# A change to a kernel

A Trainium2 kernel in raw Bass. Each change is traced through the code before it is run; then its result is given, and at the end why.

## The inputs

The reference program's inputs, by name, type and shape:

~~~text
x: float32 [8192, 128]
adj: int32 [8192, 8192]
L1_gnn_W: float32 [128, 128]
L1_gnn_a: float32 [256, 1]
L2_gnn_W: float32 [128, 128]
L2_gnn_a: float32 [256, 1]
L3_gnn_W: float32 [128, 128]
L3_gnn_a: float32 [256]
~~~

## The kernel

This version passes the check below. Parts that the changes do not touch are left out, as marked.

~~~python
from contextlib import ExitStack
import concourse.bass as bass
from concourse import mybir
F32 = mybir.dt.float32
BF16 = mybir.dt.bfloat16
FP8 = mybir.dt.float8e4
I32 = mybir.dt.int32
U32 = mybir.dt.uint32
U8 = mybir.dt.uint8
U16 = mybir.dt.uint16
ALU = mybir.AluOpType
ACT = mybir.ActivationFunctionType
AXX = mybir.AxisListType.X
P = 128
N = 8192
F = 128
T = N // P
WORD = 16
WPG = P // WORD
COLS = 2 * WPG
NW = N // WORD
EXPONENT = 0x7F800000
# ... lines 23 to 30 left out
SRT = (SLOTS + 7) // 8 * 8
CI = 512
NC = N // CI
TC = CI // P
TRB = 8
# ... lines 36 to 42 stand in the diff
TINY = 1e-30
QJ = T // 4
SPREAD_AT = 51
THETA_AT = 60
RATIO_AT = 8
CHAIN = 5
WR = 8
# ... lines 50 to 55 left out
def hold(eng, sem, value):
    eng.wait_ge(sem, value)
    if not isinstance(value, int):
        eng.sem_inc(SPARE[0], 1)
# ... lines 60 to 74 left out
class Steps:
    def __init__(self, eng, sem, base=0):
        self.eng, self.sem, self.base, self.n = eng, sem, base, 0
    def did(self, ins):
        self.n += 1
        ins.then_inc(self.sem, 1)
    def settle(self):
        if self.base + self.n > 0:
            self.eng.wait_ge(self.sem, self.base + self.n)
# ... lines 84 to 86 left out
class Tally:
    def __init__(self, eng, sem, start=0):
        self.eng, self.sem, self.n = eng, sem, 0
# ... lines 90 to 94 left out
    def did(self, ins):
        self.n += 1
        ins.then_inc(self.sem, 1)
    def settle(self):
        n, self.n = self.n, 0
        self.wait(n)
    def do(self, ins):
        self.did(ins)
        self.settle()
def neighbour_max(nc, x, adj, mask_t, x_ext, nm, deg, consts):
    ident_b, ident, powers, code_no, firsts, found, due = consts
    with ExitStack() as ctx:
        sb = lambda n, s, d: ctx.enter_context(nc.sbuf_tensor(n, s, d))
        sem = SEMS[0]
        adjb = sb("adjb", [P, PIECES, PW], I32)
        stage = sb("stage", [P, 2, T, CI], FP8)
        lone = sb("lone", [P, 2, 2, CI], FP8)
        top = sb("top", [P, 2, CI], F32)
        merged = sb("merged", [P, CI], F32)
# ... lines 114 to 119 stand in the diff
        many_high = sb("many_high", [P, DEEP - 1, MORE], F32)
        srt = sb("srt", [P, SRT], F32)
        bit = sb("bit", [P, SRT], I32)
        base = sb("base", [P, SRT], I32)
        pad = sb("pad", [P, SRT], F32)
        junk = sb("junk", [P, T], F32)
        idx = sb("idx", [P, 2, SRT], U32)
        need = sb("need", [P, 2, 4], BF16)
        need_i = sb("need_i", [1, 2, 4], I32)
        missed = sb("missed", [P, 1], F32)
        missed_all = sb("missed_all", [P, 1], F32)
# ... lines 131 to 141 stand in the diff
        x_in = sem("x_in")
        x_copied = sem("x_copied")
        split = sem("split")
        low_ready = sem("low_ready")
        low_in = sem("low_in")
        adj_in = [sem(f"adj_in{h}") for h in range(PIECES)]
        transposed = sem("transposed")
# ... lines 149 to 155 stand in the diff
        need_summed = sem("need_summed")
# ... lines 157 to 165 stand in the diff
        idx_ready = sem("idx_ready")
        upper_free = sem("upper_free")
        lower_free = sem("lower_free")
        rest_free = sem("rest_free")
        gathered = sem("gathered")
        blanked = sem("blanked")
        rest_ready = sem("rest_ready")
        missed_ready = sem("missed_ready")
        missed_shared = sem("missed_shared")
        flag_ready = sem("flag_ready")
        fb_adj = sem("fb_adj")
        fb_adj_used = sem("fb_adj_used")
# ... lines 178 to 183 stand in the diff
        xb = stage[:, 0, :, :].rearrange("p a b -> p (a b)").bitcast(F32)[:, 0:FJ * F]
        fb_rows = stage[:, 1, :, :].rearrange("p a b -> p (a b)").bitcast(I32)
        tmp = adjb[:, :, :].rearrange("p h n -> p (h n)").bitcast(F32)[:, 0:FJ * F]
        @block.sync
        def _(sp):
# ... lines 189 to 191 left out
            with sp.Fori(1, T) as t:
                for h in range(PIECES):
                    hold(sp, transposed, (t - 1) * 8 + (h + 1) * HT)
                    sp.dma_start(adjb[:, h, :], adj[bass.ds(t * P, P), h * PW:(h + 1) * PW]).then_inc(adj_in[h], 16)
            sp.wait_ge(flag_ready, 1)
            more = sp.value_load(flag[0:1, 0:1], min_val=0, max_val=1)
            with sp.If(more != 0):
                with sp.Fori(0, T) as t:
                    hold(sp, fb_adj_used, t + 1)
                    sp.dma_start(fb_rows, adj[bass.ds(t * P, P), :]).then_inc(fb_adj, 16)
                    with sp.Fori(0, N // FJ) as s:
                        hold(sp, fb_step, (t * (N // FJ) + s) * 3 + 1)
                        sp.dma_start(
                            xb, x[bass.ds(s * FJ, FJ), :].rearrange("j f -> (j f)").partition_broadcast(P),
                        ).then_inc(fb_x, 16)
        @block.gpsimd
        def _(pool):
            pool.dma_start(x_ext[0:N, :], x).then_inc(x_copied, 16)
            pool.wait_ge(low_ready, 1)
            pool.dma_start(x_ext[N:N + 1, :], top[0:1, 0, 0:F]).then_inc(low_in, 16)
# ... lines 212 to 215 left out
            pool.sem_inc(blanked, 1)
            for free in (upper_free, lower_free, rest_free):
                pool.sem_inc(free, 1)
            def gather(k, first, number, done):
                for s in range(first, first + number):
                    pool.indirect_dma_start(ring[:, s, :], None, x_ext,
                                            bass.IndirectOffsetOnAxis(ap=idx[:, k, s:s + 1], axis=0)).then_inc(done, 16)
            def report():
                extra.wait(0)
                blanks.wait(0)
                pool.sem_inc(rest_ready, 1)
            def tile(t, k):
# ... lines 228 to 236 left out
                hold(pool, need_in, t + 1)
# ... lines 238 to 248 left out
            report()
            pool.wait_ge(missed_ready, 1)
            nc.gpsimd.partition_all_reduce(missed_all[:, :], missed[:, :], P, bass.bass_isa.ReduceOp.max).then_inc(missed_shared, 1)
        @block.scalar
        def _(act):
# ... lines 254 to 275 stand in the diff
                                  stage[:, q, :, :].rearrange("p a b -> p (a b)").bitcast(U8)).then_inc(stage_out[q], 16)
            def quad_of(it, q):
                return it * 2 + q
            for k in range(TC):
                phase(k, 0, k, needs=k >= 2, pairs=(-8, {8}) if k == TC - 1 else None, quad=0)
            for k in range(TC):
                phase(TC + k, 1, k, pairs=(8 * k, set(range(1, 9))), quad=0)
            for it in range(1, NC // 2):
                for q in range(2):
                    for k in range(TC):
                        phase((it * 2 + q) * TC + k, q, k, pairs=((it * 2 + q - 1) * 32 + 8 * k, set(range(1, 9))), quad=it)
            for k in range(TC):
                phase(T + k, 0, k, turn=False, needs=k < 2, pairs=((NC - 1) * 32 + 8 * k, set(range(1, 9 if k < TC - 1 else 8))))
            for q in range(2):
                act.wait_ge(stage_out[q], (NC // 2 + 1) * 16)
        @block.tensor
        def _(pe):
            pe.wait_ge(split, 5)
            def turn(t, e):
                if e % HT == 0:
                    hold(pe, adj_in[e // HT], (t + 1) * 16)
                pe.wait_ge(evacuated, t * 8 + e + 1)
                for i in range(TRB):
# ... lines 299 to 368 stand in the diff
                phase(TC + k, 1, k, quad=0, tops=False)
            for it in range(1, NC // 2):
                for q in range(2):
                    for k in range(TC):
                        phase((it * 2 + q) * TC + k, q, k, quad=it * 2 + q - 1)
            for k in range(TC):
                phase(T + k, 0, k, turns=False, needs=k < 2, quad=NC - 1)
# ... lines 376 to 383 stand in the diff
            nc.vector.memset(top[0:1, 0, 0:F], -BIG).then_inc(low_ready, 1)
            steps.do(nc.vector.memset(ones[:, :], 1.0))
            steps.do(nc.vector.memset(need[:, :, :], 0.0))
            dve.wait_ge(x_in, 16)
            for k in range(3):
                nc.vector.tensor_copy(xs[:, k, :, :], nm[:, :, :]).then_inc(split, 1)
                dve.wait_ge(split, 2 * k + 1)
                if k < 2:
# ... lines 392 to 403 stand in the diff
                                               in1=ring[:, second:second + number, :], op=ALU.max)
            def into(s, first, second):
                tree.settle()
# ... lines 407 to 418 stand in the diff
                h = HALF
                tops = tops and quad is not None and k == 0
                def bits(ap):
# ... lines 422 to 428 stand in the diff
                    merge(quad - 1)
# ... lines 430 to 445 stand in the diff
                if extracts:
                    steps.settle()
                    steps.did(nc.vector.scalar_tensor_tensor(out=by_group(high)[:, :, 1:WPG], in0=before, scalar=0.0, in1=by_group(high)[:, :, 1:WPG],
                                                             op0=ALU.is_equal, op1=ALU.mult))
                if finishes:
                    tree.did(larger(0, 0, 1, 1))
                if extracts:
                    side.settle()
                    side.did(nc.vector.tensor_reduce(due[:, bass.ds(s, 1)], junk[:, :], axis=AXX, op=ALU.add))
                step(1)
# ... lines 456 to 466 stand in the diff
                if extracts:
                    steps.settle()
# ... lines 469 to 478 stand in the diff
                    tree.did(larger(h, h, h + h // 2, h // 2))
                if extracts:
                    steps.settle()
                    steps.did(nc.vector.tensor_tensor(out=bits(y), in0=bits(y), in1=many_no[:, :], op=ALU.bitwise_xor))
                if finishes:
                    tree.did(larger(h, h, h + h // 4, h // 4))
                for d in range(DEEP - 1):
                    if extracts:
                        steps.settle()
                        steps.did(nc.vector.tensor_scalar(bits(many_high[:, d, :]), bits(y), EXPONENT, None, ALU.bitwise_and))
# ... lines 489 to 494 left out
                    if extracts:
                        steps.settle()
                        if d + 1 < DEEP - 1:
                            steps.did(nc.vector.tensor_tensor(out=y, in0=y, in1=many_high[:, d, :], op=ALU.subtract))
                        side.did(nc.vector.tensor_tensor(out=bits(keys[:, NW + d * MORE:NW + (d + 1) * MORE]), in0=bits(many_high[:, d, :]), in1=many_no[:, :], op=ALU.bitwise_or))
                if finishes:
                    tree.settle()
                    hold(dve, lower_free, old + 2)
                    into(old, None, h).then_inc(rest_free, 1)
                if extracts:
                    side.settle()
# ... lines 506 to 508 left out
                for r in range(1, SRT // 8):
                    if extracts:
                        steps.settle()
                        steps.did(nc.vector.match_replace(out=keys[:, :], in_to_replace=srt[:, 8 * r - 8:8 * r], in_values=keys[:, :], imm_value=0.0))
                        steps.settle()
                        steps.did(nc.vector.max(out=srt[:, 8 * r:8 * r + 8], in_=keys[:, :]))
                    step(5 + r)
                if extracts:
                    steps.settle()
                    steps.did(nc.vector.tensor_scalar(pad[:, :], srt[:, :], 1.0, None, ALU.is_ge))
                    steps.did(nc.vector.tensor_scalar(bit[:, :], bits(srt[:, :]), 23, None, ALU.logical_shift_right))
                    steps.did(nc.vector.tensor_scalar(base[:, :], bits(srt[:, :]), NW - 1, 4, ALU.bitwise_and, ALU.logical_shift_left))
                    steps.settle()
                    steps.did(nc.vector.tensor_tensor(out=base[:, :], in0=base[:, :], in1=bit[:, :], op=ALU.add))
                    nc.vector.tensor_copy(need[:, (k + 1) % 2, 0:GROUPS - SURE], pad[:, FIRST[SURE]:FIRST[-1] + 1:SIZES[SURE]]).then_inc(need_made, 1)
                    side.did(nc.vector.tensor_reduce(found[:, bass.ds(s, 1)], pad[:, 0:SLOTS], axis=AXX, op=ALU.add))
                    steps.settle()
                    side.settle()
                    steps.do(nc.vector.scalar_tensor_tensor(out=pad[:, :], in0=base[:, :], scalar=-127.0 - N, in1=pad[:, :], op0=ALU.add, op1=ALU.mult))
                    nc.vector.tensor_scalar(idx[:, (k + 1) % 2, :], pad[:, :], float(N), None, ALU.add).then_inc(idx_ready, 1)
            for t in range(1, TC):
                phase(t, t, finishes=t >= 3)
            for k in range(TC):
                phase(TC + k, k, quad=0, tops=False)
            for quad in range(2, NC):
                for k in range(TC):
                    phase(quad * TC + k, k, quad=quad - 1)
            for k in range(TC):
                phase(T + k, k, extracts=k < 1, finishes=k < 3, quad=NC - 1)
            dve.wait_ge(lower_free, T + 1)
# ... lines 539 to 545 stand in the diff
            steps.do(nc.vector.scalar_tensor_tensor(out=lowest[:, :], in0=lowest[:, :], scalar=0.0, in1=deg[:, :], op0=ALU.is_le, op1=ALU.mult))
            steps.do(nc.vector.tensor_scalar(lowest[:, :], lowest[:, :], 1.0, None, ALU.min))
            steps.do(nc.vector.tensor_tensor(out=due[:, :], in0=due[:, :], in1=lowest[:, :], op=ALU.max))
            nc.vector.tensor_reduce(missed[:, :], due[:, :], axis=AXX, op=ALU.max).then_inc(missed_ready, 1)
            dve.wait_ge(missed_shared, 1)
            nc.vector.tensor_copy(flag[:, :], missed_all[:, :]).then_inc(flag_ready, 1)
            dve.wait_ge(flag_ready, 1)
            for q in range(2):
                dve.wait_ge(stage_out[q], (NC // 2 + 1) * 16)
            more = dve.value_load(flag[0:1, 0:1], min_val=0, max_val=1)
            with dve.If(more != 0):
                dve.sem_inc(fb_adj_used, 1)
                dve.sem_inc(fb_step, 1)
                chunks = N // FJ
                with dve.Fori(0, T) as t:
# ... lines 561 to 563 left out
                    nc.vector.tensor_scalar(lim, lim, -1.0, BIG, ALU.add, ALU.mult).then_inc(nm_done, 1)
                    nc.vector.memset(ring[:, 0, :], -BIG).then_inc(nm_done, 1)
                    hold(dve, nm_done, t * 3 + 3)
                    with dve.Fori(0, chunks) as s:
                        n = (t * chunks + s) * 3 + 1
                        hold(dve, fb_x, (t * chunks + s + 1) * 16)
                        nc.vector.tensor_tensor(
                            out=tmp.rearrange("p (j f) -> p j f", f=F), in0=xb.rearrange("p (j f) -> p j f", f=F),
                            in1=lim[:, bass.ds(s * FJ, FJ)].unsqueeze(2).to_broadcast([P, FJ, F]), op=ALU.min).then_inc(fb_step, 1)
                        hold(dve, fb_step, n + 1)
                        nc.vector.tensor_reduce(ring[:, 1, :], tmp.rearrange("p (j f) -> p f j", f=F), axis=AXX, op=ALU.max).then_inc(fb_step, 1)
# ... lines 575 to 577 left out
                    nc.vector.tensor_copy(nm[:, bass.ds(t, 1), :].rearrange("p o f -> p (o f)"), ring[:, 0, :]).then_inc(fb_adj_used, 1)
                    hold(dve, fb_adj_used, t + 2)
def first_norm(nc, x, X, deg, has, stats):
    with ExitStack() as ctx:
        sem = SEMS[0]
        bn = ctx.enter_context(nc.sbuf_tensor("bn0", [P, T, 6], F32))
# ... lines 584 to 602 left out
def normalise(nc, dve, act_sqrt, sqrt_done, s, X, stats, rstd):
    s.do(nc.vector.tensor_scalar(rstd[:, :], stats[:, :, 1], EPS, None, ALU.add))
    dve.sem_inc(act_sqrt, 1)
# ... lines 606 to 609 left out
def attention_layer(nc, layer, W, a_src, a_dst, mask_t, X, has, stats, rstd, ident, lastrow, nhd, dest):
    cut = layer == 1
    with ExitStack() as ctx:
        sb = lambda n, s, d: ctx.enter_context(nc.sbuf_tensor(f"{n}_{layer}", s, d))
        names = [0]
        def sem(n):
            names[0] += 1
            return SEMS[0](f"{n}_{layer}")
        XT = sb("XT", [P, N], F32)
        GX = sb("GX", [P, T, F], F32)
# ... lines 620 to 645 left out
        banks = [ctx.enter_context(nc.psum_tensor(f"bank{i}_{layer}", [P, 512], F32)) for i in range(8)]
        with ExitStack() as pctx:
# ... lines 648 to 666 left out
            def _(pool):
                pool.wait_ge(dm_sb, 1)
                nc.gpsimd.partition_all_reduce(D[:, 0:1 + cut], dm[:, 0:1 + cut], P, bass.bass_isa.ReduceOp.max).then_inc(d_all, 1)
            @block.tensor
            def _(pe):
                pe.wait_ge(w_in, 48)
                nc.tensor.transpose(banks[4][:, 0:P], Wn[:, :], ident[:, :]).then_inc(wt_ps, 1)
# ... lines 674 to 679 left out
                for g in range(NG):
                    if g >= 4:
                        pe.wait_ge(ev, g - 3)
                    for k in range(4):
                        last = nc.tensor.transpose(banks[g % 4][:, k * P:(k + 1) * P], X[:, 4 * g + k, :], ident[:, :])
                    last.then_inc(tr, 1)
                pe.wait_ge(u_sb, 2)
                pe.wait_ge(ev, NG)
                for t in range(T):
                    last = nc.tensor.matmul(banks[6][:, 3 * t:3 * t + 3], XT[:, t * P:(t + 1) * P], U3[:, :], start=True, stop=True)
                last.then_inc(sd_ps, 1)
# ... lines 691 to 694 left out
            def _(act):
                act.wait_ge(act_sqrt, 1)
                nc.scalar.activation(rstd[:, :], rstd[:, :], ACT.Sqrt).then_inc(sqrt_done, 1)
                for g in range(NG):
                    act.wait_ge(tr, g + 1)
                    nc.scalar.activation(XT[:, g * CI:(g + 1) * CI], banks[g % 4][:, :], ACT.Copy).then_inc(ev, 1)
# ... lines 701 to 707 left out
            def _(dve):
                s = Steps(dve, step)
                if not cut:
                    s.do(nc.vector.tensor_tensor(out=cm[:, :], in0=ident[:, :], in1=lastrow[:, :], op=ALU.subtract))
                    dve.sem_inc(cm_sb, 1)
                normalise(nc, dve, act_sqrt, sqrt_done, s, X, stats, rstd)
                dve.sem_inc(x_ready, 1)
# ... lines 715 to 732 left out
                nc.vector.tensor_reduce(dm[:, 0:1], sdh[:, :, 1], axis=AXX, op=ALU.max).then_inc(dm_sb, 1)
# ... lines 734 to 739 left out
                dve.sem_inc(nb_sb, 1)
                if not cut:
                    s.do(nc.vector.tensor_reduce(zc[:, :], XT[:, :], axis=AXX, op=ALU.add))
                    s.do(nc.vector.tensor_scalar(zc[:, :], zc[:, :], 1.0 / N, None, ALU.mult))
                    dve.sem_inc(mean_sb, 1)
# ... lines 745 to 854 left out
        if cut:
            @block.gpsimd
            def _(pool):
                chain_steps = Tally(pool, chain)
                def next_parts(c):
                    nc.gpsimd.tensor_copy(now[:, :, :], colparts[:, bass.ds(c * TC, TC), :]).then_inc(now_made, 1)
                next_parts(0)
                def chunk(c, b):
# ... lines 863 to 874 left out
                    nc.gpsimd.tensor_copy(xt[:, :], XT[:, bass.ds(c * CI, CI)]).then_inc(xt_made, 1)
# ... lines 876 to 878 left out
        else:
            @block.gpsimd
            def _(pool):
                def load(c, b):
                    pool.dma_start(nhc[0:1, b, :], nhd[:, bass.ds(c * CI, CI)]).then_inc(nh_in[b], 16)
# ... lines 884 to 890 left out
        def _(pe):
            def row_terms(c):
                if cut and (not isinstance(c, int) or c > 0):
                    hold(pe, th_done, c)
                nc.tensor.matmul(row_bank[:, :], Urep[:, :], XT[:, bass.ds(c * CI, CI)], start=True, stop=True).then_inc(z_ps, 1)
            def turn_parts(c):
# ... lines 897 to 899 left out
                for k in range(TC):
                    last = nc.tensor.transpose(parts_ps[:, k * P:(k + 1) * P], now[:, k, :], ident16[:, :])
                last.then_inc(parts_turned, 1)
            def post(c, b):
# ... lines 904 to 909 left out
                for k in range(TC):
# ... lines 911 to 913 left out
                    if cut:
                        nc.tensor.matmul(hb[0][:, k * F:(k + 1) * F], lhs, Wn[:, :], start=True, stop=True)
                        last = nc.tensor.matmul(xw[:, k * F:(k + 1) * F], xt[:, k * P:(k + 1) * P], Wn[:, :], start=True, stop=True)
                    else:
                        nc.tensor.matmul(out[:, o:o + F + 1], lhs, Wa[:, :], start=True, stop=False)
                        last = nc.tensor.matmul(out[:, o:o + F + 1], nhc[0:1, b, k * P:(k + 1) * P], mrow[0:1, :], start=False, stop=True)
                last.then_inc(post_ps, 1)
# ... lines 921 to 929 left out
            def denominators(c, b, j):
                for d in range(2):
                    g_in_order.wait()
                for d in range(2):
                    at = 64 * d
                    nc.tensor.matmul(banks[4][at:at + 8, :], dest["kg"][:, j + d, :], above[:, (j + d) % AR, :],
                                     start=(j == 0), stop=(j == T - 2), skip_group_check=True)
                    last = nc.tensor.matmul(banks[4][at + 32:at + 40, :], dest["km"][:, j + d, :], m[:, b, j + d, :],
                                            start=(j == 0), stop=(j == T - 2), skip_group_check=True)
                last.then_inc(g_used, 2)
# ... lines 940 to 947 left out
            def turn_sums(c):
# ... lines 949 to 951 left out
                for k in range(TC):
                    last = nc.tensor.matmul(den_ps[:, 3 * k:3 * k + 3], den7[:, k * P:(k + 1) * P], dest["sel"][:, :, 0], start=True, stop=True)
                last.then_inc(den_turned, 1)
            def turn_limits(c):
                hold(pe, limit_made, c + 1)
                hold(pe, z_made, c + 1)
                for k in range(TC):
                    last = nc.tensor.transpose(theta_ps[:, k * P:(k + 1) * P], limit[:, k:k + 1].to_broadcast([P, P]), ident[:, :])
                last.then_inc(theta_turned, 1)
            def chunk(c, b, first, last_chunk=False):
# ... lines 962 to 972 left out
                for j in range(T):
# ... lines 974 to 988 left out
                    last = nc.tensor.matmul(acc[b][:, :], GX[:, j, :], w[:, j % WR, :], start=(j == 0), stop=(j == T - 1))
                    last.then_inc(w_used, 1)
            w_in_order = Tally(pe, w_made)
            g_in_order = Tally(pe, g_made, 2) if cut else None
            if cut:
                pe.sem_inc(g_made, 2)
            chunks(pe, chunk, post, True)
        @block.scalar
        def _(act):
            def take(c, b):
                hold(act, w_used, WR + (c + 1) * T)
                hold(act, num_used, c + 1)
                nc.scalar.activation(num[:, :], acc[b][:, :], ACT.Copy).then_inc(num_ready, 1)
# ... lines 1002 to 1004 left out
            def chunk(c, b, first):
                hold(act, q_used, c + 1)
                hold(act, z_ps, c + 1)
                nc.scalar.activation(z[:, b, :], banks[7][:, :], ACT.Relu, bias=D[:, 0:1]).then_inc(z_made, 1)
# ... lines 1009 to 1013 left out
            def row_values(c, b):
                hold(act, parts_turned, c + 1)
                nc.scalar.activation(parts[0:3, :], parts_ps[:, :], ACT.Copy).then_inc(parts_made, 1)
                hold(act, q_used, c + 1)
                hold(act, z_ps, c + 1)
                nc.scalar.activation(qb[:, b, :], row_bank[:, :], ACT.Relu, bias=D[:, 0:1]).then_inc(z_made, 1)
                hold(act, z_made, c + 1)
                nc.scalar.activation(qb[:, b, :], qb[:, b, :], ACT.Exp, scale=-0.8).then_inc(q_ready, 1)
            def take_xw(c):
                hold(act, post_ps, c + 1)
                nc.scalar.activation(hp[:, :, :].rearrange("p k f -> p (k f)"), xw[:, :], ACT.Copy).then_inc(xw_made, 1)
            def limits(c, b, expo_of=None):
                for j in range(T):
# ... lines 1027 to 1032 left out
                    nc.scalar.activation(above[:, j % AR, :], lift_ps[j % 2][:, :], ACT.Sigmoid, bias=offset[:, j:j + 1], saturate=False).then_inc(g_made, 1)
                hold(act, g_used, AR + (c + 1) * T)
                nc.scalar.activation(den7[:, :], banks[4][:, :], ACT.Copy).then_inc(den_sb, 1)
                hold(act, den_turned, c + 1)
                hold(act, ratio_made, c + 1)
                nc.scalar.activation(den3[:, :, :].rearrange("p k n -> p (k n)"), den_ps, ACT.Copy).then_inc(den_taken, 1)
# ... lines 1039 to 1043 left out
                nc.scalar.activation(theta[:, b, :], theta_ps[:, :], ACT.Copy).then_inc(th_done, 1)
# ... lines 1045 to 1055 left out
            if cut:
                act.sem_inc(g_used, AR)
# ... lines 1058 to 1072 left out
        def _(dve):
            dve.sem_inc(post_used, 1)
            dve.sem_inc(num_used, 1)
            dve.sem_inc(w_used, WR)
            if cut:
                dve.sem_inc(ratio_made, 1)
            dve.sem_inc(q_used, 2)
# ... lines 1080 to 1093 left out
            def post(c, b):
                hold(dve, post_ps, c + 1)
                if not cut:
                    dve.sem_inc(num_used, 1)
# ... lines 1098 to 1114 left out
                dve.sem_inc(post_used, 1)
                nc.vector.tensor_scalar(ex, hp[:, :, :], 0.0, None, ALU.min).then_inc(mn_done, 1)
            def post_rest(c, b):
# ... lines 1118 to 1122 left out
                if cut:
                    dve.sem_inc(num_used, 1)
                for k in range(TC):
                    last = nc.vector.bn_stats(bn[:, k, :], X[:, bass.ds(c * TC + k, 1), :].rearrange("p o f -> p (o f)"))
                s.do(last)
                for k in range(TC):
                    last = nc.vector.bn_aggr(mv[:, k, :], bn[:, k, :])
                s.do(last)
                s.do(nc.vector.tensor_copy(stats[:, bass.ds(c * TC, TC), :], mv[:, :, :]))
            def chunk(c, b, first, last_chunk=False):
                q = qb[:, b, :]
                hold(dve, q_ready, c + 1)
                if cut:
                    hold(dve, th_done, c + 1)
                    def keep(j):
                        if j % QJ == 0:
                            hold(dve, mask_in[b][j // QJ], wait_of(c, b))
                        nc.vector.scalar_tensor_tensor(out=u[:, j % 4, :], in0=theta[:, b, :], scalar=E[:, j:j + 1], in1=m[:, b, j, :],
                                                       op0=ALU.is_le, op1=ALU.mult, saturate=False).then_inc(u_made, 1)
# ... lines 1142 to 1167 left out
                dve.sem_inc(q_used, 1)
# ... lines 1169 to 1174 left out
def program(nc, x, adj, W1, a1, W2, a2, W3, a3, out):
# ... lines 1176 to 1178 left out
    with ExitStack() as ctx:
        SPARE[:] = [ctx.enter_context(nc.semaphore("spare"))]
        sb = lambda n, s, d: ctx.enter_context(nc.sbuf_tensor(n, s, d))
        X = sb("X", [P, T, F], F32)
        ident = sb("ident", [P, P], F32)
        lastrow = sb("lastrow", [P, P], F32)
        deg = sb("deg", [P, T], F32)
# ... lines 1186 to 1189 left out
        with Phase(nc), ExitStack() as c0:
            sb0 = lambda n, s, d: c0.enter_context(nc.sbuf_tensor(n, s, d))
            ident_b = sb0("ident_b", [P, P], BF16)
            powers = sb0("powers", [P, COLS], BF16)
            code_no = sb0("code_no", [P, NW], I32)
            firsts = sb0("firsts", [P, P], BF16)
            with ExitStack() as c1:
# ... lines 1197 to 1230 left out
                def _(dve):
                    dve.wait_ge(made, 5)
                    nc.vector.tensor_copy(ident_b[:, :], ident[:, :]).then_inc(used, 1)
                    nc.vector.tensor_scalar(power_i[:, :], power_i[:, :], 23, None, ALU.logical_shift_left).then_inc(used, 1)
                    dve.wait_ge(made, 7)
                    nc.vector.tensor_copy(powers[:, 0:WPG], power_i[:, :].bitcast(F32)).then_inc(again, 1)
                    nc.vector.memset(powers[:, COLS - 1:COLS], 1.0).then_inc(again, 1)
                    dve.wait_ge(made, 10)
                    nc.vector.tensor_copy(powers[:, WPG:COLS - 1], earlier[:, :]).then_inc(again, 1)
                    dve.wait_ge(made, 15)
                    nc.vector.tensor_copy(firsts[:, :], firsts_f[:, :, :].rearrange("p w b -> p (w b)")).then_inc(again, 1)
# ... lines 1242 to 1244 left out
        with Phase(nc), ExitStack() as c2:
# ... lines 1246 to 1251 left out
            def _(dve):
                nc.vector.tensor_scalar(nohas[:, :], has[:, :], -1.0, 1.0, ALU.mult, ALU.add).then_inc(a, 1)
# ... lines 1254 to 1256 left out
            def _(pe):
                pe.wait_ge(a, 1)
                nc.tensor.transpose(tps[:, :], nohas[:, :], ident[:, :]).then_inc(b, 1)
# ... lines 1260 to 1274 left out
        with Phase(nc), ExitStack() as c3:
# ... lines 1276 to 1278 left out
            def _(dve):
                normalise(nc, dve, want, got, Steps(dve, step), X, stats, rstd)
                dve.sem_inc(ready, 1)
# ... lines 1282 to 1307 left out
~~~

## The check

Each version is built for the chip and then run in the instruction-level simulator with its race detector on. The run must end, and the outputs must be finite and agree with the reference within bounds. A version can fail by a data race, a semaphore race, a deadlock, NaN or inf, wrong values, a read of memory that it has not written, or a refusal by the build. The simulator fills memory that was never written with NaN and refuses most reads of bytes that still belong to an earlier tile.

## Change 1, to the kernel above

~~~diff
--- before.py
+++ after.py
@@ -36,7 +36,11 @@
 PIECES = 4
 PW = N // PIECES
 HT = PW // P // TRB
-COUNT_AT = {2: (0, 1), 3: (2,), 4: (3,), 5: (4,), 6: (5,), 7: (6, 7)}
+COUNT_AT = {2: (0, 1), 3: (2,), 4: (3,), 6: (4, 5), 7: (6, 7)}
+HALVES = 2
+NEED_AT = 2
+TOP_AT = 2
+PAIRS = T // 2
 BIG = 3.0e38
 EPS = 1e-5
 THR = 1e-4
@@ -114,6 +118,7 @@
         ring = sb("ring", [P, SLOTS, F], F32)
         xs = sb("xs", [P, 3, T, F], BF16)
         codes = sb("codes", [P, NW], F32)
+        extra_words = sb("extra_words", [P, T, COLS - WPG], BF16)
         keys = sb("keys", [P, NW + (DEEP - 1) * MORE], F32)
         many = sb("many", [P, MORE], F32)
         many_no = sb("many_no", [P, MORE], I32)
@@ -131,11 +136,10 @@
         flag = sb("flag", [P, 1], I32)
         ones = sb("ones", [P, 1], BF16)
         tp = [ctx.enter_context(nc.psum_tensor(f"tp{i}", [P, TRB, P], BF16)) for i in range(2)]
-        tally = ctx.enter_context(nc.psum_tensor("tally", [P, T, COLS], F32))
-        first_ps = ctx.enter_context(nc.psum_tensor("first_ps", [P, 2, CI], F32))
-        sums = ctx.enter_context(nc.psum_tensor("sums", [P, 2, CI], F32))
-        cnt, code_ps, before = tally[:, :, COLS - 1], tally[:, :, 0:WPG], tally[:, :, WPG:COLS - 1]
-        turned_ps = tp[1][:, :, :].rearrange("p a b -> p (a b)").bitcast(F32)
+        tally = ctx.enter_context(nc.psum_tensor("tally", [P, T // HALVES, COLS], F32))
+        first_ps = ctx.enter_context(nc.psum_tensor("first_ps", [P, CI], F32))
+        sums = ctx.enter_context(nc.psum_tensor("sums", [P, 2, 2, CI], F32))
+        cnt, before = extra_words[:, :, COLS - 1 - WPG], extra_words[:, :, 0:COLS - 1 - WPG]
         need_ps = tp[1][0:1, 0, 0:8].bitcast(F32)
         high = keys[:, 0:NW]
         low_half = adjb[:, :, :].bitcast(BF16).rearrange("p h (n two) -> p h n two", two=2)[:, :, :, 0]
@@ -149,7 +153,8 @@
         evacuated = sem("evacuated")
         stage_out = [sem("stage_out0"), sem("stage_out1")]
         counted = sem("counted")
-        cnt_used = sem("cnt_used")
+        tally_out = sem("tally_out")
+        codes_used = sem("codes_used")
         first_made = sem("first_made")
         lone_made = sem("lone_made")
         need_made = sem("need_made")
@@ -157,9 +162,7 @@
         need_in = sem("need_in")
         sums_ready = sem("sums_ready")
         sums_used = sem("sums_used")
-        top_turned = sem("top_turned")
         top_merged = sem("top_merged")
-        top_used = sem("top_used")
         dve_step = sem("dve_step")
         side_step = sem("side_step")
         ring_step = sem("ring_step")
@@ -178,6 +181,10 @@
         fb_x = sem("fb_x")
         fb_step = sem("fb_step")
         nm_done = sem("nm_done")
+        def pair_at(quad, n):
+            return quad * PAIRS + n + (quad if n >= TOP_AT else max(quad - 1, 0))
+        def top_at(quad):
+            return (quad + 1) * PAIRS + quad + (TOP_AT if quad < NC - 1 else 0)
         block = ctx.enter_context(nc.Block())
         lim = xs[:, :, :, :].rearrange("p k t f -> p (k t f)").bitcast(F32)[:, 0:N]
         FJ = 32
@@ -254,22 +261,37 @@
             act.sem_inc(evacuated, 2)
             for q in range(2):
                 act.sem_inc(stage_out[q], 16)
-            def lone_pair(p, b):
-                hold(act, first_made, p + 1)
-                nc.scalar.activation(lone[:, b, :, :], first_ps[:, :, :], ACT.Relu, saturate=False).then_inc(lone_made, 1)
+            def lone_half(p, a):
+                act.wait_ge(first_made, 2 * p + a + 1)
+                nc.scalar.activation(lone[:, p % 2, a, :], first_ps[:, :], ACT.Relu, saturate=False).then_inc(lone_made, 1)
+            def take_tally(t, h):
+                act.wait_ge(counted, HALVES * t + h + 1)
+                if t > 0:
+                    act.wait_ge(codes_used, t)
+                g = T // HALVES
+                words = codes[:, :].rearrange("p (g w) -> p g w", w=WPG)
+                nc.scalar.activation(words[:, h * g:(h + 1) * g, :], tally[:, :, 0:WPG], ACT.Copy).then_inc(tally_out, 1)
+                nc.scalar.activation(extra_words[:, h * g:(h + 1) * g, :], tally[:, :, WPG:COLS], ACT.Copy).then_inc(tally_out, 1)
             def phase(t, q, k, turn=True, needs=True, pairs=None, quad=None):
                 for e in range(8):
+                    paired = pairs is not None and e + 1 in pairs[1]
+                    if paired:
+                        lone_half(pairs[0] + e + 1, 0)
+                    if e == 0 and 0 < t <= T:
+                        take_tally(t - 1, 1)
                     if turn:
                         if k == 0 and e == 0:
                             hold(act, stage_out[q], (quad + 1) * 16)
                         hold(act, transposed, t * 8 + e + 1)
                         nc.scalar.activation(stage[:, q, e * TRB:(e + 1) * TRB, k * P:(k + 1) * P],
                                              tp[e % 2][:, :, :].bitcast(U16), ACT.Sign, saturate=False).then_inc(evacuated, 1)
-                    if e == 0 and needs:
+                    if paired:
+                        lone_half(pairs[0] + e + 1, 1)
+                    if e == NEED_AT and needs:
                         hold(act, need_summed, t - 1)
                         nc.scalar.activation(need_i[0:1, k % 2, :], need_ps, ACT.Copy).then_inc(need_in, 1)
-                    if pairs is not None and e + 1 in pairs[1]:
-                        lone_pair(pairs[0] + e + 1, (e + 1) % 2)
+                    if e == 5 and turn:
+                        take_tally(t, 0)
                 if turn and k == TC - 1:
                     hold(act, evacuated, 2 + (t + 1) * 8)
                     act.dma_start(mask_t[bass.ds(quad_of(quad, q), 1), :, :].rearrange("c p n -> p (c n)"),
@@ -299,70 +321,73 @@
                     j = (e * TRB + i) * P
                     last = nc.tensor.transpose(tp[e % 2][:, i, :], low_half[:, j // PW, j % PW:j % PW + P], ident_b[:, :])
                 last.then_inc(transposed, 1)
-            def rows_in_need(s, k, turns):
-                hold(pe, evacuated, (s + 2) * 8 + 2 if turns else T * 8 + 2)
+            def rows_in_need(s, k, turned):
+                hold(pe, evacuated, turned)
                 hold(pe, need_made, s + 1)
                 nc.tensor.matmul(need_ps, ones[:, :], need[:, k % 2, :], start=True, stop=True).then_inc(need_summed, 1)
             def count(q, k, e):
                 for g in range(e * TRB, (e + 1) * TRB):
-                    last = nc.tensor.matmul(tally[:, g, :], stage[:, q, g, k * P:(k + 1) * P], powers[:, :], start=True, stop=True)
+                    last = nc.tensor.matmul(tally[:, g % (T // HALVES), :], stage[:, q, g, k * P:(k + 1) * P], powers[:, :], start=True, stop=True)
                 return last
-            def firsts_of(p, q, n):
-                hold(pe, lone_made, p)
-                for a in range(2):
-                    last = nc.tensor.matmul(first_ps[:, a, :], firsts[:, :], stage[:, q, 2 * n + a, :], start=True, stop=True)
-                last.then_inc(first_made, 1)
-            def sum_pair(p, b, n):
-                hold(pe, lone_made, p + 1)
-                hold(pe, sums_used, p + 1)
-                for a in range(2):
-                    for part_ in range(3):
-                        last = nc.tensor.matmul(sums[:, a, :], xs[:, part_, 2 * n + a, :], lone[:, b, a, :], start=(part_ == 0), stop=(part_ == 2))
+            def first_half(p, q, n, a):
+                if 2 * p + a > 0:
+                    pe.wait_ge(lone_made, 2 * p + a)
+                nc.tensor.matmul(first_ps[:, :], firsts[:, :], stage[:, q, 2 * n + a, :], start=True, stop=True).then_inc(first_made, 1)
+            def sum_half(quad, n, a):
+                p, at = quad * PAIRS + n, pair_at(quad, n)
+                pe.wait_ge(lone_made, 2 * p + a + 1)
+                if a == 0:
+                    pe.wait_ge(sums_used, at + 1)
+                for part_ in range(3):
+                    last = nc.tensor.matmul(sums[:, at % 2, a, :], xs[:, part_, 2 * n + a, :], lone[:, p % 2, a, :], start=(part_ == 0), stop=(part_ == 2))
+                if a == 1:
+                    last.then_inc(sums_ready, 1)
+            def turn_top(quad):
+                at = top_at(quad)
+                pe.wait_ge(top_merged, quad + 1)
+                pe.wait_ge(sums_used, at + 1)
+                for k in range(TC):
+                    last = nc.tensor.transpose(sums[:, at % 2, 0, k * P:(k + 1) * P], merged[:, k * P:(k + 1) * P], ident[:, :])
                 last.then_inc(sums_ready, 1)
-            def turn_top(quad):
-                hold(pe, top_merged, quad + 1)
-                for k in range(TC):
-                    last = nc.tensor.transpose(turned_ps[:, k * P:(k + 1) * P], merged[:, k * P:(k + 1) * P], ident[:, :])
-                last.then_inc(top_turned, 1)
             def phase(t, q, k, turns=True, needs=True, quad=None, tops=True):
                 for e in range(8):
+                    n = 8 * k + e
+                    p = None if quad is None else quad * PAIRS + n
+                    ahead = None
+                    if quad is not None and n + 1 < PAIRS:
+                        ahead = (p + 1, 1 - q, n + 1)
+                    elif quad is not None and turns:
+                        ahead = (p + 1, q, 0)
+                    if ahead is not None:
+                        first_half(*ahead, 0)
                     if turns:
-                        if e == 1 and needs:
+                        if e == NEED_AT + 1 and needs:
                             hold(pe, need_in, t - 1)
-                        if e == 1 and k == 0 and quad is not None and tops:
-                            hold(pe, top_used, quad)
                         turn(t, e)
-                    if e == 0 and needs:
-                        rows_in_need(t - 2, k, turns)
-                    n = 8 * k + e
                     if quad is not None:
-                        p = quad * 32 + n
-                        if k == 0 and e == 0 and tops:
-                            firsts_of(p + 1, 1 - q, n + 1)
-                            sum_pair(p, n % 2, n)
-                            hold(pe, evacuated, t * 8 + 2 if turns else T * 8 + 2)
-                            if needs:
-                                hold(pe, need_in, t - 1)
-                            turn_top(quad - 1)
-                        else:
-                            if n + 1 < 32:
-                                firsts_of(p + 1, 1 - q, n + 1)
-                            elif turns:
-                                firsts_of(p + 1, q, 0)
-                            sum_pair(p, n % 2, n)
-                    elif k == TC - 1 and e == 7:
-                        hold(pe, evacuated, t * 8 + 8 + 2)
+                        sum_half(quad, n, 0)
+                    if ahead is not None:
+                        first_half(*ahead, 1)
+                    if e == NEED_AT and needs:
+                        rows_in_need(t - 2, k, t * 8 + NEED_AT + 2 if turns else T * 8 + 2)
+                    if quad is None and k == TC - 1 and e == 7:
+                        hold(pe, evacuated, t * 8 + 3)
                         for a in range(2):
-                            last = nc.tensor.matmul(first_ps[:, a, :], firsts[:, :], stage[:, q, a, :], start=True, stop=True)
-                        last.then_inc(first_made, 1)
-                    if turns and e >= 2:
-                        if e == 2:
-                            hold(pe, cnt_used, t + 1)
+                            first_half(0, q, 0, a)
+                    if turns and e in COUNT_AT:
+                        if e == 2 and t > 0:
+                            pe.wait_ge(tally_out, 2 * HALVES * t)
+                        if e == 6:
+                            pe.wait_ge(tally_out, 2 * HALVES * t + 2)
                         hold(pe, evacuated, t * 8 + COUNT_AT[e][-1] + 1 + 2)
                         for block_ in COUNT_AT[e]:
                             last = count(q, k, block_)
-                        if e == 7:
+                        if e in (4, 7):
                             last.then_inc(counted, 1)
+                    if quad is not None:
+                        sum_half(quad, n, 1)
+                        if n == TOP_AT - 1 and tops:
+                            turn_top(quad - 1)
             for k in range(TC):
                 phase(k, 0, k, needs=k >= 2)
             for k in range(TC):
@@ -376,8 +401,7 @@
             turn_top(NC - 1)
         @block.vector
         def _(dve):
-            dve.sem_inc(sums_used, 1)
-            dve.sem_inc(cnt_used, 1)
+            dve.sem_inc(sums_used, 2)
             steps = Steps(dve, dve_step)
             side = Steps(dve, side_step)
             tree = Steps(dve, ring_step)
@@ -392,12 +416,14 @@
                     nc.vector.tensor_tensor(out=nm[:, :, :], in0=nm[:, :, :], in1=xs[:, k, :, :], op=ALU.subtract).then_inc(split, 1)
                     dve.wait_ge(split, 2 * k + 2)
             dve.wait_ge(low_in, 16)
-            def pair(p, n):
-                hold(dve, sums_ready, p + 1)
+            def pair(quad, n):
+                at = pair_at(quad, n)
+                dve.wait_ge(sums_ready, at + 1)
                 if n == 0:
-                    nc.vector.tensor_copy(top[:, :, :], sums[:, :, :]).then_inc(sums_used, 1)
+                    nc.vector.tensor_copy(top[:, :, :], sums[:, at % 2, :, :]).then_inc(sums_used, 1)
                 else:
-                    nc.vector.tensor_tensor(out=top[:, :, :], in0=top[:, :, :], in1=sums[:, :, :], op=ALU.max).then_inc(sums_used, 1)
+                    dve.wait_ge(sums_used, 2 + pair_at(quad, n - 1) + 1)
+                    nc.vector.tensor_tensor(out=top[:, :, :], in0=top[:, :, :], in1=sums[:, at % 2, :, :], op=ALU.max).then_inc(sums_used, 1)
             def larger(to, first, second, number):
                 tree.settle()
                 return nc.vector.tensor_tensor(out=ring[:, to:to + number, :], in0=ring[:, first:first + number, :],
@@ -407,12 +433,13 @@
                 one = lambda i: nm[:, bass.ds(s, 1), :] if i is None else ring[:, i:i + 1, :]
                 return nc.vector.tensor_tensor(out=nm[:, bass.ds(s, 1), :], in0=one(first), in1=one(second), op=ALU.max)
             def merge(quad):
-                hold(dve, sums_used, (quad + 1) * (T // 2) + 1)
+                dve.wait_ge(sums_used, 2 + pair_at(quad, PAIRS - 1) + 1)
                 nc.vector.tensor_tensor(out=merged[:, :], in0=top[:, 0, :], in1=top[:, 1, :], op=ALU.max).then_inc(top_merged, 1)
             def take_top(quad):
-                hold(dve, top_turned, quad + 1)
+                at = top_at(quad)
+                dve.wait_ge(sums_ready, at + 1)
                 tiles = nm[:, bass.ds(quad * TC, TC), :].rearrange("p k f -> p (k f)")
-                nc.vector.tensor_tensor(out=tiles, in0=tiles, in1=turned_ps, op=ALU.max).then_inc(top_used, 1)
+                nc.vector.tensor_tensor(out=tiles, in0=tiles, in1=sums[:, at % 2, 0, :], op=ALU.max).then_inc(sums_used, 1)
             def phase(t, k, extracts=True, finishes=True, quad=None, tops=True):
                 s = t - 1
                 old = t - 3
@@ -422,7 +449,9 @@
                     return ap.bitcast(I32)
                 def step(e):
                     if quad is not None:
-                        pair(quad * 32 + 8 * k + e, 8 * k + e)
+                        pair(quad, 8 * k + e)
+                        if tops and e == TOP_AT - 1:
+                            take_top(quad - 1)
                 x, y = codes[:, :], many[:, :]
                 by_group = lambda ap: ap.rearrange("p (g w) -> p g w", w=WPG)
                 if tops:
@@ -430,16 +459,14 @@
                 if finishes:
                     hold(dve, gathered, (old + 1) * 16 * SIZES[0])
                     larger(0, 0, h // 2, h // 2).then_inc(upper_free, 1)
-                if extracts:
-                    hold(dve, counted, s + 1)
-                    steps.did(nc.vector.tensor_scalar(bits(by_group(high)), bits(code_ps), EXPONENT, None, ALU.bitwise_and))
-                    side.did(nc.vector.tensor_scalar(junk[:, :], cnt, -1.0, 0.0, ALU.add, ALU.max))
-                    side.did(nc.vector.tensor_reduce(deg[:, bass.ds(s, 1)], cnt, axis=AXX, op=ALU.add))
                 if tops:
                     hold(dve, top_merged, quad)
                 step(0)
-                if tops:
-                    take_top(quad - 1)
+                if extracts:
+                    dve.wait_ge(tally_out, 2 * HALVES * (s + 1))
+                    steps.did(nc.vector.tensor_scalar(bits(high), bits(x), EXPONENT, None, ALU.bitwise_and))
+                    side.did(nc.vector.tensor_scalar(junk[:, :], cnt, -1.0, 0.0, ALU.add, ALU.max))
+                    side.did(nc.vector.tensor_reduce(deg[:, bass.ds(s, 1)], cnt, axis=AXX, op=ALU.add))
                 if finishes:
                     hold(dve, upper_free, old + 2)
                     tree.did(larger(0, 0, h // 4, h // 4))
@@ -456,11 +483,11 @@
                 if extracts:
                     steps.settle()
                     side.settle()
-                    nc.vector.tensor_tensor(out=by_group(x), in0=code_ps, in1=by_group(high), op=ALU.subtract).then_inc(cnt_used, 1)
+                    steps.did(nc.vector.tensor_tensor(out=x, in0=x, in1=high, op=ALU.subtract))
                 if finishes:
                     into(old, 0, 2).then_inc(lower_free, 1)
                 if extracts:
-                    hold(dve, cnt_used, s + 2)
+                    steps.settle()
                     steps.do(nc.vector.tensor_scalar(bits(high), bits(x), EXPONENT, None, ALU.bitwise_and))
                     steps.did(nc.vector.tensor_tensor(out=x, in0=x, in1=high, op=ALU.subtract))
                 step(2)
@@ -469,10 +496,10 @@
                     steps.did(nc.vector.tensor_tensor(out=bits(x), in0=bits(x), in1=code_no[:, :], op=ALU.bitwise_or))
                     side.did(nc.vector.tensor_tensor(out=bits(high), in0=bits(high), in1=code_no[:, :], op=ALU.bitwise_or))
                     steps.settle()
-                    steps.did(nc.vector.max(out=y, in_=x))
+                    nc.vector.max(out=y, in_=x).then_inc(codes_used, 1)
                 step(3)
                 if extracts:
-                    steps.settle()
+                    dve.wait_ge(codes_used, s + 1)
                     steps.did(nc.vector.tensor_scalar(many_no[:, :], bits(y), NW - 1, None, ALU.bitwise_and))
                 if finishes:
                     hold(dve, rest_ready, old + 2)
@@ -539,7 +566,7 @@
             dve.wait_ge(rest_free, T + 1)
             merge(NC - 1)
             take_top(NC - 1)
-            dve.wait_ge(top_used, NC)
+            dve.wait_ge(sums_used, 2 + top_at(NC - 1) + 1)
             lowest = junk
             steps.do(nc.vector.tensor_reduce(lowest[:, :], nm[:, :, :], axis=AXX, op=ALU.min))
             steps.did(nc.vector.tensor_tensor(out=due[:, :], in0=due[:, :], in1=found[:, :], op=ALU.not_equal))
~~~

### Trace

1. Hunks in order.
 - Constants: `COUNT_AT` regrouped; `HALVES`, `NEED_AT`, `TOP_AT`, `PAIRS = 32` added.
 - SBUF: new `extra_words` [128,64,8] BF16.
 - PSUM: `tally` halved, `first_ps` one half, `sums` [P,2,2,512]; `cnt`/`before` now view `extra_words`; `turned_ps` and `code_ps` gone.
 - Semaphores: `tally_out`, `codes_used` in; `cnt_used`, `top_turned`, `top_used` out.
 - `pair_at`/`top_at` number the uses of `sums`.
 - Scalar: `lone_half`, `take_tally`, need copy moved to e=2.
 - Tensor: `first_half`, `sum_half`, `turn_top` into `sums`, reordered `phase`.
 - Vector: initial `sums_used` 2; `pair`, `merge`, `take_top` renumbered; extraction reads `codes`; `max` raises `codes_used`; final wait changed.

2. PSUM space. `tp` is 2 × 2048 B. `tally` is 32·16·4 = 2048 B, `first_ps` 512·4 = 2048 B, `sums` 4·2048 B. The total is 2+1+1+4 = 8 banks, exactly the eight banks per partition that the Trainium skill gives for PSUM. Each matmul output stays in one bank.

3. SBUF. `extra_words` adds 64·8·2 = 1024 B per partition. The visible large tiles are adjb 32 KiB, stage 64, xs 48, nm 32, and lone, top, merged, codes, code_no and keys together about 14, which gives roughly 190 KiB. `SLOTS`, which sizes `ring`, is left out, so the total cannot be formed.

4. Numbering of `sums`. Quad 0: `pair_at` gives 0..31. Quad 1: n=0→32, n=1→33, `top_at(0)`=32+0+2=34, n=2→32+2+1=35, n=31→64. Quad 2: n=0→64+0+1=65, n=1→66, `top_at(1)`=64+1+2=67, n=2→68. Quad 15: n=31→480+31+15=526; `top_at(15)`=512+15+0=527. There is no gap and no repeat. Tensor issues `turn_top(quad - 1)` after `sum_half(quad, 1, 1)`; Vector runs `take_top(quad - 1)` after `pair(quad, 1)`. The orders agree. The final wait 2+527+1=530 equals 2 initial plus 528 uses.

5. Double buffering of `sums`. Item `at` waits `sums_used, at + 1`; with 2 initial, uses 0..at-2 are complete, and at-2 is the previous owner of buffer `at % 2`. Half 1 follows half 0 in program order and `sums_ready` sits on its last matmul. The skill's TensorE page states that matmuls start and complete in program order. So Vector reads one pair of banks while Tensor writes the other; no bank conflict.

6. `first_ps`, now single. `first_half` number i waits `lone_made >= i`; `lone_half` number i waits `first_made >= i+1`. Strict alternation. Does `lone[:, p % 2, a, :]` get overwritten under `sum_half(p-2)`? `first_half(p,0)` is issued at iteration p-1, after `sum_half(p-2,1)`, and its completion gates the Relu. In-order matmul completion closes that. At e=7, k=3, half 0 of `first_half` for the next quad runs before `turn(t,7)` and half 1 after it; they read groups 0 and 1 of `stage[q]`, evacuated at e=0, while turn(t,6) has already waited `evacuated` t·8+7, which covers real evacuations through e=4.

7. Start-up, t=3, e=7: Tensor turns, waits `evacuated` 3·8+3=27 (25 real, through e=0 of tile 3), issues `first_half(0,0)`, then needs `lone_made` 1. Scalar at e=7 does `lone_half(0,0)` before evacuation 7, so it is served, and then half 1. No cycle.

8. `tally`. Blocks 0–3 (groups 0–31) end at e=4, `counted`=2t+1; blocks 4–7 at e=7, 2t+2. `take_tally(t,0)` at Scalar e=5 waits 2t+1; `take_tally(t-1,1)` at e=0 waits 2t. Each adds 2 to `tally_out`. Tensor e=2 waits 4t, e=6 waits 4t+2. Middle trip t=20: 80 after tile 19 half 1, 82 after tile 20 half 0. Last: `0 < t <= T` lets t=64 take tile 63's half, reaching 256, which Vector waits for in phase T.

9. `codes` and `extra_words` reuse. `take_tally(t,·)` for t>0 waits `codes_used, t`, raised by `max(out=y, in_=x)` of Vector phase t on tile t-1. Are `before` and `cnt` finished by then? The `before` read is in `steps`, the `cnt` reads in `side`; `steps.settle()` and `side.settle()` precede `x = x - high`, well before `max`. No later printed line reads `codes`. `many_no` from y waits `codes_used, s + 1`, replacing the removed settle.

10. Does this wait form a cycle? Scalar e=5 of phase t needs Vector's max, which needs `tally_out` 4t (Scalar e=0), pairs e=0..2, the top, and gathers of tile t-3. Those gathers come behind `need_in` t-3, from phase t-2. Tensor e=0..4 supplies pairs and `counted`; `sum_half` at e=2, k=0 needs n=1 used, which step 1 does before max. The tail also runs: phase T+1 needs `need_made` 64 from Vector phase T, whose pairs all come from Tensor phase T.

11. `need_ps` in tp[1]. Tensor at e=2 waits `evacuated` t·8+4, real t·8+2, so e=1's tp[1] is free. Turn 3 waits `need_in, t - 1`. With `turns=False` the old explicit `need_in` wait is gone: could phase T+1 overwrite before Scalar's copy in phase T? Scalar's copy at e=2 precedes `lone_half` at e=3, and `first_half` later waits that `lone_made`; Scalar's queue is strict FIFO by the skill's PSUM page, so the copy is behind it.

12. Values and operands. Copies of `tally` to `codes` are fp32. `before` is at most 112 and `cnt` at most 128, exact in BF16; `deg` is F32. Each half slice of `words`, [P,32,8], matches its `tally` slice. `powers` columns 8..14 and 15 map to `extra_words` 0..6 and 7. Vector still has one PSUM input per instruction.

13. `top` and `merged`. Each pair waits `sums_used` for the previous pair, `merge` waits for n=31, and pair 0 follows `hold(dve, top_merged, quad)`. `merged` is rewritten only after `take_top` saw its transpose. `take_top(14)` writes nm tiles 56–59 while phase 64 writes 61: disjoint.

14. Weighing. No certain fault was found. The riskiest new access is Scalar overwriting `codes`/`extra_words`, closed by `act.wait_ge(codes_used, t)` behind Vector's settles; next is step 11's implicit order. The unseen SBUF total remains a small doubt. The forecast is a pass.

Verdict before the run: it passes the check (chance of passing: 80 in 100).

### Result

The version passed the check. It also gave the right result on a Trainium2 chip.

## Why change 1 passed

A near version deadlocked:

~~~text
DeadlockException: Deadlock detected!
simulate(): machine quiescent with 47 timeline(s) still parked — deadlock:
  core 0 I-21102: parked on SemWait { wait: SyncWait { sync_type: semaphore, id: 125, ant_name: Some("sums_ready"), wait_mode: sem_ge_imm, wait_value: Some(1), wait_reg: None }, receive_overhead_ns: 7 }
  core 0 I-251: parked on SemWait { wait: SyncWait { sync_type: semaphore, id: 113, ant_name: Some("transposed"), wait_mode: sem_ge_reg, wait_value: None, wait_reg: Some("SP_tmp_248") }, receive_overhead_ns: 0 }
[cut]
~~~

From that version to this one:

~~~diff
--- before.py
+++ after.py
@@ -278,5 +278,5 @@
                     if paired:
                         lone_half(pairs[0] + e + 1, 0)
-                    if e == 0 and t > 0:
+                    if e == 0 and 0 < t <= T:
                         take_tally(t - 1, 1)
                     if turn:
@@ -372,5 +372,5 @@
                         rows_in_need(t - 2, k, t * 8 + NEED_AT + 2 if turns else T * 8 + 2)
                     if quad is None and k == TC - 1 and e == 7:
-                        hold(pe, evacuated, t * 8 + 8 + 2)
+                        hold(pe, evacuated, t * 8 + 3)
                         for a in range(2):
                             first_half(0, q, 0, a)
@@ -423,4 +423,5 @@
                     nc.vector.tensor_copy(top[:, :, :], sums[:, at % 2, :, :]).then_inc(sums_used, 1)
                 else:
+                    dve.wait_ge(sums_used, 2 + pair_at(quad, n - 1) + 1)
                     nc.vector.tensor_tensor(out=top[:, :, :], in0=top[:, :, :], in1=sums[:, at % 2, :, :], op=ALU.max).then_inc(sums_used, 1)
             def larger(to, first, second, number):
~~~

The easiest place to break is the start-up handshake at tile t=3, e=7. Scalar now issues `lone_half(0, 0)`, which waits `first_made` 1, ahead of that step's evacuation; Scalar's queue is FIFO (PSUM page). So Tensor must make `first_half(0, q, 0, 0)` without needing that evacuation. `hold(pe, evacuated, t * 8 + 3)` asks 27, minus the initial 2 gives 25: all of tiles 0–2 and e=0 of tile 3, whose eight row groups include groups 0 and 1.

The near version asked `t * 8 + 8 + 2` = 34, that is 32 evacuations, including e=7 of tile 3. Scalar was held at `first_made` 1 in front of it, and Tensor would raise `first_made` only after it: a cycle, by the code. The message fits: `sums_ready` with wait value 1 is Vector's `pair(0, 0)`, which never got its first sum. The parked `transposed` wait is likely sync's row load; Tensor had stopped with `transposed` at 32, one increment per eight transposes.

In the kernel before the change the 34 was safe because `lone_pair` stood after the evacuation in the loop body.

The bound `t <= T` prevents a later hang: at t=65, `take_tally(64, 1)` would wait `counted` 130, while 64 tiles give 128. That hang is not run alone; the first cycle comes earlier.

The trace in hindsight. The forecast was right. Step 7 decided it: 27, 25 real evacuations, and `lone_half(0,0)` served before evacuation 7. Step 8 also closed the tail, with `take_tally` ending at tile 63 and 256 on `tally_out`. Step 14 named the `codes` overwrite as riskiest; the near run points to step 7's handshake instead. Step 11 leans on Scalar's strict FIFO for completion order, which the PSUM page states only of the queue. Step 3 rested on the left-out `SLOTS`; the pass settles that the SBUF space suffices.

To carry over. When a consumer's wait moves ahead of an evacuation on its in-order engine, recheck that the producer it waits for does not itself wait for that evacuation, with start-up and final-trip semaphore values worked out.
